# A change to a kernel

A Trainium2 kernel in raw Bass. Each change is traced through the code before it is run; then its result is given, and at the end why.

## The inputs

From the reference program:

~~~python
kernel_name = 'mk_decoder_postln_d1_seqx_r8_9555d8'
~~~

The reference program's inputs, by name, type and shape:

~~~text
x: float32 [4, 256, 256]
ctx_2048: float32 [4, 64, 256]
mask_BxS2_bk0: bool [4, 64]
L0_attn_Wq: float32 [256, 256]
L0_attn_Wk: float32 [256, 256]
L0_attn_Wv: float32 [256, 256]
L0_attn_Wo: float32 [256, 256]
L0_attn_gate: float32 [1, 16, 1, 1]
L0_xattn_norm_w: float32 [256]
L0_xattn_wq: float32 [256, 256]
L0_xattn_wk: float32 [256, 256]
L0_xattn_wv: float32 [256, 256]
L0_xattn_wo: float32 [256, 256]
L0_xattn_wg: float32 [256, 256]
L0_ffn_gate_w: float32 [64, 256]
L0_ffn_wg: float32 [64, 256, 96]
L0_ffn_wu: float32 [64, 256, 96]
L0_ffn_wd: float32 [64, 96, 256]
~~~

## The kernel

This version passes the check below. Parts that the changes do not touch are left out, as marked.

~~~python
from contextlib import ExitStack
import concourse.bass as bass
from concourse import mybir
import numpy as np
ALU = mybir.AluOpType
ACT = mybir.ActivationFunctionType
F32 = mybir.dt.float32
BF16 = mybir.dt.bfloat16
I32 = mybir.dt.int32
U8 = mybir.dt.uint8
AX = mybir.AxisListType
B, T, D = 4, 256, 256
P = 128
NT, NC = T // P, D // P
NH, HD = 16, 16
HC = NH // NC
HV = HD + 1
VW = 32
HG = P // VW
MEM = 64
E, TOPK, INNER, CAP = 64, 8, 96, 64
PAIRS = E // 2
RING = 8
LATE = 11
LATE_GRP = 4
GU_W, WD_W = 2 * 2 * NC * INNER, 2 * D
ROW = D + E
NTOK = B * T
TILES = NTOK // P
ROWS = NTOK + CAP
GRING = 6
YRING = 6
LAG = 5
CHAINS = 3
NEG = -1.0e30
GROUPS_Q = ((0, 3), (0, 2), (0, 1))
GROUPS_K = ((0, 1), (0, 1), (0, 1), (1, 2), (1, 2), (2, 3))
SPLIT_ROWS = 6 * HD
GRP = 8
W_NAMES = ("q", "k", "v", "o", "xq", "xg", "xo", "xk", "xv")
CONST = {}
# ... lines 42 to 46 left out
CONST_W = _at
PARAM_W = NH + NC
def build(nc, x_tok, x_feat, weights, router, params, ctx_feat, mask_row, mask_col, consts,
          wgu, wd, out):
    with ExitStack() as ctx:
        def sb(name, shape, dt=F32):
            return ctx.enter_context(nc.sbuf_tensor(name, shape, dt))
        def ps(name, shape, dt=F32):
            return ctx.enter_context(nc.psum_tensor(name, shape, dt))
        early = sb("early", [P, LATE * (GU_W + WD_W)])
        taken = [0]
        def carve(shape, dt=F32):
            n = int(np.prod(shape)) * (1 if dt == F32 else 2) // (1 if dt == F32 else 4)
            v = early[:, taken[0]:taken[0] + n]
            taken[0] += n
            assert taken[0] <= LATE * (GU_W + WD_W)
            names = " ".join("abcdef"[:len(shape)])
            v = v if dt == F32 else v.bitcast(dt)
            return v.rearrange(f"p ({names}) -> p {names}", **dict(zip("abcdef", shape)))
# ... lines 66 to 68 left out
        identb = sb("identb", [P, P], BF16)
# ... lines 70 to 84 left out
        memory = sb("memory", [P, NC, HC * HV])
        q_op = carve([NH, T], BF16)
        k_op = carve([NH, T], BF16)
        nmax = sb("nmax", [P, NH, NT])
        nmax_parts = sb("nmax_parts", [P, NT, 2, NH], BF16)
# ... lines 90 to 106 left out
        xn = sb("xn", [P, NT, D])
        xn_f = sb("xn_f", [P, NC, T])
        xq_f = sb("xq_f", [P, NC, T])
        ctx_sb = sb("ctx_sb", [P, NC, B, 2, MEM])
# ... lines 111 to 121 left out
        xp_t = sb("xp_t", [P, NT, NH // 2, P])
        sgate = sb("sgate", [P, NT, D])
        rsum = sb("rsum", [P, NT, NH])
        xatt = sb("xatt", [P, NT, D])
# ... lines 126 to 158 left out
        def place(p):
            if RING <= p < RING + LATE:
                return late_gu[:, p - RING], late_wd[:, p - RING]
            r = p if p < RING else (p - LATE) % RING
            return gu_sb[:, r], wd_sb[:, r]
        def loaded(p):
            if RING <= p < RING + LATE:
                g = (p - RING) // LATE_GRP
                return S["late"][g], 32 * (min((g + 1) * LATE_GRP, LATE) - g * LATE_GRP)
            n = p if p < RING else p - LATE
            return S["gu"][n % RING], 32 * (n // RING + 1)
        ACCS = 2 * CHAINS
        fin = early[:, 0:TILES * ACCS * D].rearrange("p (t f d) -> p t f d", t=TILES, f=ACCS)
        fin_base = [32 * len(range(t, PAIRS - LATE, RING)) for t in range(TILES)]
        SA = ps("SA", [P, 1024])
        SB = ps("SB", [P, 1024])
        O = ps("O", [P, 2, 512])
        M = ps("M", [P, 2, 512])
        slot = (SA, SB)
        part_d = nc.dram_tensor("part_d", [B, 2, 3, P, NC, T], BF16, kind="Internal").ap()
        row_d = nc.dram_tensor("row_d", [ROWS, ROW], F32, kind="Internal").ap()
        acc_d = [nc.dram_tensor(f"acc_d{c}", [2 * ROWS, D], F32, kind="Internal").ap() for c in range(CHAINS)]
        PER = dict(
            xf_in=16, xt_in=16, qk_mm=1, v_mm=1, rot=2, rope=2, v_ev=1, high=1, rest_r=1, mid=1, low=1, parts_out=16,
            op_in=16 * (len(GROUPS_Q) + len(GROUPS_K)), fmin=1, fexp=1, feat=1, kfeat_mm=1, kfeat_ev=1,
            mem_mm=1, memory=1, lin_mm=1, s1_mm=GRP, s1_max=GRP, nmax_hi=1, nmax_lo=1, nmax_mm=1, nmax_rows=4,
            s2_mm=GRP, s2_exp=GRP, av_mm=GRP, att_ev=2, att_mm=1, r_lin=2, r_att=2, mix=2, mixed=1, mixed_mm=1, mixed_ev=1, o_mm=1,
            res1=1, stats=4, mv=4, var=2, rstd=2, x1=2, sq=2, ssum=1, rinv=1, xn=2, xn_mm=1, xn_ev=2,
            xq_mm=1, xq_ev=1, gate_mm=1, gate_th=1, kblk=2, x_mm=2, xmax=2, xsub=2, xexp=2,
            xpt_mm=2, xpt_ev=2, xav_mm=2, rsum=2, xatt=1, xatt_mm=1, xatt_ev=1, xo_mm=1, ygate=1, res2=1,
            x2=2, x2_mm=1, x2_ev=1, lg_mm=1, lmax=1, eprob=2, top=2, tsum=1,
            trec=1, left=2, wraw=1, wrow=2, keys=2, keycol=1, keys_mm=1, keys_ev=1, first=CAP // 8, drop=CAP // 8,
            kept=1, row_out=32,
        )
        S = {n: ctx.enter_context(nc.semaphore(n)) for n in PER}
        for n in ("consts", "wqk_in", "wv_in", "w_in", "par_in", "ctx_in", "gates", "setup", "zeroed", "first_key", "vzero",
                  "zero_out", "maskf", "mbias", "xk_mm", "xk_ev", "xv_mm", "xv_ev", "xv_blk", "k_rows",
                  "slots", "tok_mm", "gt_mm", "xin", "gu_mm", "htanh",
                  "hgate", "hid", "hid_mm", "hid_ev", "wd_mm", "yw", "fadd", "fpool", "fstat", "fmv", "fvar",
                  "frstd", "fout", "stored", "passed"):
            S[n] = ctx.enter_context(nc.semaphore(n))
        S["gu"] = [ctx.enter_context(nc.semaphore(f"gu_in{r}")) for r in range(RING)]
        S["gath"] = [ctx.enter_context(nc.semaphore(f"gathered{r}")) for r in range(GRING)]
        S["late"] = [ctx.enter_context(nc.semaphore(f"late_in{r}")) for r in range(-(-LATE // LATE_GRP))]
        S["scat"] = [ctx.enter_context(nc.semaphore(f"scatter{c}")) for c in range(CHAINS)]
        SEEDED = dict(
            sync=("parts_out", "row_out"), gpsimd=("low",), scalar=("mixed_ev", "eprob"),
            vector=("x2", "xn", "feat", "nmax_lo", "drop", "kept", "ygate", "mix", "mixed", "res1", "keys_ev"),
            tensor=("x_mm", "s1_mm", "s2_mm", "av_mm", "lin_mm", "xn_mm", "gate_mm"))
        BASE = {n: 1 for names in SEEDED.values() for n in names}
        def seed(eng, names):
            for n in names:
                eng.sem_inc(S[n], 1)
        def need(eng, name, b, k=None):
            eng.wait_ge(S[name], b * PER[name] + (PER[name] if k is None else k) + BASE.get(name, 0))
            if eng is nc.sync:
                passed(eng, "passed")
        def prev(eng, name, b):
            eng.wait_ge(S[name], b * PER[name] + BASE[name])
            if eng is nc.sync:
                passed(eng, "passed")
        def passed(eng, which="passed"):
            eng.sem_inc(S[which], 1)
        def pipelined(eng, iteration):
            iteration(None, None, 0)
            iteration(0, None, 1)
            with eng.Fori(1, B - 1) as a:
                iteration(a, a - 1, a + 1)
            iteration(B - 1, B - 2, None)
            iteration(None, B - 1, None)
        def load_pair(eng, p):
            gu_p, wd_p = place(p)
            sem, _ = loaded(p)
            eng.dma_start(gu_p, wgu[p]).then_inc(sem, 16)
            eng.dma_start(wd_p, wd[p]).then_inc(sem, 16)
        block = ctx.enter_context(nc.Block())
        @block.sync
        def _(sp):
# ... lines 237 to 246 left out
            def iteration(a, b, c):
# ... lines 248 to 250 left out
                if c is not None:
# ... lines 252 to 257 left out
                    prev(sp, "s2_mm", c)
                    for op, w, groups in ((q_op, 0, GROUPS_Q), (k_op, 1, GROUPS_K)):
                        at = 0
                        for lo, hi in groups:
# ... lines 262 to 268 left out
                    if a is None:
                        sp.wait_ge(S["zeroed"], 1)
                        sp.dma_start(row_d[NTOK:ROWS, :], zeros[0:CAP, 0:ROW]).then_inc(S["zero_out"], 16)
                        for n in range(CHAINS):
                            sp.dma_start(acc_d[n].rearrange("(p r) d -> p r d", p=P),
                                         zeros[:, 0:D].unsqueeze(1).broadcast_to([P, 2 * ROWS // P, D])
                                         ).then_inc(S["zero_out"], 16)
                if a is not None and b is None:
# ... lines 277 to 320 left out
            def norm_scale(b, ln):
                need(pool, "mv", b, NT * ln)
                if ln == 2:
                    need(pool, "x1", b)
                else:
                    prev(pool, "x2", b)
                passed(pool)
                nc.gpsimd.tensor_scalar(rstd[:], mv[:, :, 1], 1e-5, None, ALU.add).then_inc(S["var"], 1)
                need(pool, "var", b, ln)
                nc.gpsimd.tensor_tensor(rstd[:], rstd[:], mhalf[:, 0:NT], ALU.pow).then_inc(S["rstd"], 1)
# ... lines 331 to 358 left out
            def gather(p):
                if p >= GRING:
                    pool.wait_ge(S["hid"], 2 * (p - GRING + 1))
                nc.gpsimd.indirect_dma_start(gath[:, p % GRING, :], None, row_d,
                                             bass.IndirectOffsetOnAxis(ap=idx_in[:, p:p + 1], axis=0)).then_inc(S["gath"][p % GRING], 16)
            def scatter(p):
                pool.wait_ge(S["yw"], p + 1)
                if p >= CHAINS:
                    pool.wait_ge(S["scat"][p % CHAINS], 16 * (p // CHAINS))
                nc.gpsimd.indirect_dma_start(acc_d[p % CHAINS], bass.IndirectOffsetOnAxis(ap=idx_out[:, p:p + 1], axis=0),
                                             yw[:, p % YRING, :], None, bounds_check=2 * ROWS - 1, oob_is_err=True,
                                             compute_op=ALU.add).then_inc(S["scat"][p % CHAINS], 16)
# ... lines 371 to 375 left out
            def final_half(t):
                pool.wait_ge(S["gu"][t], fin_base[t] + 16 * CHAINS)
                by_two = fin[:, t].rearrange("p (c h) d -> p c h d", h=2)
                nc.gpsimd.tensor_tensor(by_two[:, 1:, 0], by_two[:, 1:, 0], by_two[:, 1:, 1], ALU.add).then_inc(S["fpool"], 1)
# ... lines 380 to 389 left out
        def _(act):
# ... lines 391 to 395 left out
            act.wait_ge(S["par_in"], 16)
            nc.scalar.activation(gate_tmp[:], par[:, 0:NH], ACT.Exp, scale=-1.0).then_inc(S["gates"], 1)
            def setup():
                act.wait_ge(S["xk_mm"], 1)
                nc.scalar.activation(xk_f[:].rearrange("p c b m -> p (c b m)"), M[:, 0, :], ACT.Copy).then_inc(S["xk_ev"], 1)
                nc.scalar.activation(k_op[SPLIT_ROWS:P],
                                     con[SPLIT_ROWS:P, CONST["place_of_row"]].unsqueeze(2).broadcast_to([32, NH, T]),
                                     ACT.Copy).then_inc(S["k_rows"], 1)
                nc.scalar.activation(identb[:], ident, ACT.Copy).then_inc(S["k_rows"], 1)
            def iteration(a, b, c):
                def exp_group(g):
                    need(act, "s2_mm", a, g + 1)
                    if g >= 2:
                        need(act, "av_mm", a, g - 1)
                    nc.scalar.activation(probs[:, g % 2].rearrange("p a k t -> p (a k t)"), slot[g % 2][:], ACT.Exp,
                                         scale=HD ** -0.5).then_inc(S["s2_exp"], 1)
                def features_exp():
                    need(act, "fmin", c)
                    nc.scalar.activation(rot_a[:], rot_a[:], ACT.Exp).then_inc(S["fexp"], 1)
                def high_part():
                    need(act, "rope", c)
                    prev(act, "parts_out", c)
                    nc.scalar.activation(parts[:, :, 0], qk[:], ACT.Copy).then_inc(S["high"], 1)
                def middle_part():
                    need(act, "rest_r", c)
                    nc.scalar.activation(parts[:, :, 1], rest[:], ACT.Copy).then_inc(S["mid"], 1)
                def context_turned(t):
                    need(act, "xpt_mm", b, t + 1)
                    nc.scalar.activation(xp_t[:, t].rearrange("p j q -> p (j q)"), M[:].rearrange("p a c -> p (a c)"),
                                         ACT.Copy).then_inc(S["xpt_ev"], 1)
                def context_out():
                    need(act, "xatt_mm", b)
                    nc.scalar.activation(xatt_f[:].rearrange("p c t -> p (c t)"), M[:, 0, :], ACT.Copy).then_inc(S["xatt_ev"], 1)
                def router_rows():
                    need(act, "x2_mm", b)
                    nc.scalar.activation(x2_f[:].rearrange("p c t -> p (c t)"), M[:, 0, :], ACT.Copy).then_inc(S["x2_ev"], 1)
                def router_exp():
                    need(act, "lmax", b)
                    for t in range(NT):
                        nc.scalar.activation(eprob[:, t], M[:, 1, t * E:(t + 1) * E], ACT.Exp,
                                             bias=lmax[:, t:t + 1]).then_inc(S["eprob"], 1)
                if b is not None:
                    for t in range(NT):
                        need(act, "x1", b, t + 1)
                        nc.scalar.activation(sq[:, t], x1[:, t], ACT.Square, accum_out=ssum[:, t:t + 1]).then_inc(S["sq"], 1)
                    need(act, "xn_mm", b)
                    for n in range(NC):
                        nc.scalar.activation(xn_f[:, n], M[:, 0, n * T:(n + 1) * T], ACT.Copy,
                                             scale=par[:, NH + n:NH + n + 1]).then_inc(S["xn_ev"], 1)
                    need(act, "xq_mm", b)
                    nc.scalar.activation(xq_f[:].rearrange("p c t -> p (c t)"), M[:, 1, :], ACT.Copy).then_inc(S["xq_ev"], 1)
                    need(act, "gate_mm", b)
                    prev(act, "ygate", b)
                    nc.scalar.activation(sgate[:].rearrange("p t d -> p (t d)"), M[:, 0, :], ACT.Tanh, scale=0.5
                                         ).then_inc(S["gate_th"], 1)
                    for t in range(NT):
                        need(act, "xsub", b, t + 1)
                        nc.scalar.activation(xp[:, t], xp[:, t], ACT.Exp, scale=HD ** -0.5).then_inc(S["xexp"], 1)
                    context_turned(0)
                if a is not None:
                    need(act, "nmax_mm", a)
                    for i in range(4):
                        nc.scalar.activation(q_op[SPLIT_ROWS:P, 4 * i:4 * i + 4],
                                             SA[0:32, 0:512].bitcast(BF16)[:, 0:T].unsqueeze(1).broadcast_to([32, 4, T]),
                                             ACT.Copy).then_inc(S["nmax_rows"], 1)
                    exp_group(0)
                if b is not None:
                    context_turned(1)
                if a is not None:
                    exp_group(1)
                if c is not None:
                    high_part()
                if a is not None:
                    exp_group(2)
                if c is not None:
                    features_exp()
                if a is not None:
                    exp_group(3)
                if c is not None:
                    middle_part()
                if a is not None:
                    exp_group(4)
                if b is not None:
                    context_out()
                if a is not None:
                    exp_group(5)
                    exp_group(6)
                    exp_group(7)
                    for i in range(2):
                        need(act, "av_mm", a)
                        nc.scalar.activation(att_f[:, 2 * i:2 * i + 2].rearrange("p g t -> p (g t)"), O[:, i, :],
                                             ACT.Copy).then_inc(S["att_ev"], 1)
                if b is not None:
                    router_rows()
                if c is not None:
                    need(act, "v_mm", c)
# ... lines 492 to 499 left out
                if a is not None:
                    need(act, "mixed_mm", a)
                    nc.scalar.activation(mixed_f[:].rearrange("p c t -> p (c t)"), SB[:, 0:512], ACT.Copy).then_inc(S["mixed_ev"], 1)
                if b is not None:
                    router_exp()
            pipelined(act, iteration)
            for i in range(PAIRS + 3):
                if 1 <= i <= PAIRS:
                    p = i - 1
                    act.wait_ge(S["gu_mm"], p + 1)
                    if p >= 2:
                        act.wait_ge(S["hgate"], p - 1)
                    nc.scalar.activation(htanh[:, p % 2, :], M[:, p % 2, 0:INNER], ACT.Tanh, scale=0.5).then_inc(S["htanh"], 1)
                if 2 <= i <= PAIRS + 1:
                    p = i - 2
# ... lines 515 to 518 left out
                if i >= 3:
                    p = i - 3
                    act.wait_ge(S["wd_mm"], p + 1)
                    if p >= YRING:
                        act.wait_ge(S["scat"][(p - YRING) % CHAINS], 16 * ((p - YRING) // CHAINS + 1))
                    nc.scalar.activation(yw[:, p % YRING, :], slot[p % 2][:, 0:D], ACT.Copy, scale=0.5).then_inc(S["yw"], 1)
        @block.vector
        def _(dve):
# ... lines 527 to 529 left out
            def setup():
# ... lines 531 to 537 left out
                nc.vector.tensor_copy(maskf[:], maskc[:]).then_inc(S["maskf"], 1)
                nc.vector.tensor_scalar(mbias[:], maskr[:].unsqueeze(2).broadcast_to([1, B, HC, MEM]), -1.0, -NEG,
                                        ALU.add, ALU.mult).then_inc(S["mbias"], 1)
                dve.wait_ge(S["maskf"], 1)
                nc.vector.tensor_copy(xv_m[:, :, :, HD:HV], maskf[:].unsqueeze(2).unsqueeze(3).broadcast_to([P, B, NH, 1])
                                      ).then_inc(S["xv_ev"], 1)
                for b in range(B):
                    if b % 2 == 0:
                        dve.wait_ge(S["xv_mm"], b // 2 + 1)
                    nc.vector.tensor_scalar(xv_m[:, b, :, 0:HD],
                                            SB[:, b * D:(b + 1) * D].rearrange("p (h d) -> p h d", h=NH),
                                            maskf[:, b:b + 1], None, ALU.mult).then_inc(S["xv_ev"], 1)
                dve.wait_ge(S["xv_ev"], 1 + B)
# ... lines 551 to 555 left out
            def statistics(b, ln):
                need(dve, f"res{ln}", b)
                for t in range(NT):
                    nc.vector.bn_stats(stats[:, t], res[:, t]).then_inc(S["stats"], 1)
                need(dve, "stats", b, NT * ln)
                passed(dve, "passed")
                for t in range(NT):
                    nc.vector.bn_aggr(mv[:, t], stats[:, t]).then_inc(S["mv"], 1)
            def normalized(b, ln, dst, x_sem):
                need(dve, "mv", b, NT * ln)
                need(dve, "rstd", b, ln)
                for t in range(NT):
                    nc.vector.tensor_scalar(dst[:, t, 0:D], res[:, t], mv[:, t, 0:1], rstd[:, t:t + 1],
                                            ALU.subtract, ALU.mult).then_inc(S[x_sem], 1)
            def scores_less_max(b, t):
                need(dve, "x_mm", b, t + 1)
                sc = M[:].rearrange("p a c -> p (a c)").rearrange("p (h m) -> p h m", m=MEM)
                nc.vector.tensor_reduce(xmax[:, t], sc, AX.X, ALU.max).then_inc(S["xmax"], 1)
                need(dve, "xmax", b, t + 1)
                nc.vector.tensor_tensor(xp[:, t], sc, xmax[:, t].unsqueeze(2).broadcast_to([P, NH, MEM]),
                                        ALU.subtract).then_inc(S["xsub"], 1)
# ... lines 577 to 590 left out
            def iteration(a, b, c):
                def score_max(g):
                    need(dve, "s1_mm", a, g + 1)
                    nc.vector.tensor_reduce(nmax[:, 2 * g:2 * g + 2, :].rearrange("p h t -> p (h t)"),
                                            slot[g % 2][:].rearrange("p (n k) -> p n k", k=T), AX.X, ALU.max,
                                            negate=True).then_inc(S["s1_max"], 1)
                def rotate():
                    need(dve, "qk_mm", c)
                    prev(dve, "feat", c)
                    src = O[:].rearrange("p a (c t) -> p (a c) t", c=NC)
                    nc.vector.tensor_tensor(rot_a[:].rearrange("p a c t -> p (a c) t"), src,
                                            cos.unsqueeze(1).broadcast_to([P, 2 * NC, T]), ALU.mult).then_inc(S["rot"], 1)
                    nc.vector.tensor_tensor(rot_b[:].rearrange("p a c t -> p (a c) t"), src,
                                            sin.unsqueeze(1).broadcast_to([P, 2 * NC, T]), ALU.mult).then_inc(S["rot"], 1)
                    need(dve, "rot", c)
                    prev(dve, "low", c)
                    nc.vector.tensor_tensor(qk[:, :, 0], rot_a[:, :, 0], rot_b[:, :, 1], ALU.subtract).then_inc(S["rope"], 1)
                    nc.vector.tensor_tensor(qk[:, :, 1], rot_a[:, :, 1], rot_b[:, :, 0], ALU.add).then_inc(S["rope"], 1)
                    need(dve, "rope", c)
                    nc.vector.tensor_scalar(rot_a[:], qk[:], 0.0, None, ALU.min).then_inc(S["fmin"], 1)
                def features():
                    need(dve, "fexp", c)
                    prev(dve, "lin_mm", c)
                    nc.vector.scalar_tensor_tensor(feat[:].rearrange("p a c t -> p (a c t)"),
                                                   qk[:].rearrange("p a c t -> p (a c t)"), 0.0,
                                                   rot_a[:].rearrange("p a c t -> p (a c t)"), ALU.max, ALU.add
                                                   ).then_inc(S["feat"], 1)
                def memory_heads():
                    need(dve, "mem_mm", c)
                    nc.vector.tensor_tensor(
                        memory[:].rearrange("p c (h v) -> p c h v", v=HV),
                        O[:, 0, 0:NC * HC * HV].rearrange("p (c h v) -> p c h v", c=NC, h=HC),
                        con[:, CONST["head_of_row"]].unsqueeze(1).unsqueeze(3).broadcast_to([P, NC, HC, HV]), ALU.mult
                    ).then_inc(S["memory"], 1)
                def memory_out():
                    need(dve, "lin_mm", c)
                    lin = O[:, :, 0:NH * HV].rearrange("p t (h v) -> p t h v", v=HV)
                    nc.vector.reciprocal(r_lin[:], lin[:, :, :, HD]).then_inc(S["r_lin"], 1)
                    need(dve, "r_lin", c, 1)
                    nc.vector.tensor_tensor(r_lin[:], r_lin[:], gate_mem[:].unsqueeze(1).broadcast_to([P, NT, NH]),
                                            ALU.mult).then_inc(S["r_lin"], 1)
                    need(dve, "r_lin", c)
                    nc.vector.tensor_tensor(mix_a[:], lin[:, :, :, 0:HD], r_lin[:].unsqueeze(3).broadcast_to([P, NT, NH, HD]),
                                            ALU.mult).then_inc(S["mix"], 1)
                def context_out():
                    need(dve, "xav_mm", b)
                    xo = M[:, :, 0:NH * HV].rearrange("p t (h v) -> p t h v", v=HV)
                    nc.vector.tensor_scalar(rsum[:], xo[:, :, :, HD], 1e-30, None, ALU.max).then_inc(S["rsum"], 1)
                    need(dve, "rsum", b, 1)
                    nc.vector.reciprocal(rsum[:], rsum[:]).then_inc(S["rsum"], 1)
                    need(dve, "rsum", b)
                    nc.vector.tensor_tensor(xatt[:].rearrange("p t (h d) -> p t h d", h=NH), xo[:, :, :, 0:HD],
                                            rsum[:].unsqueeze(3).broadcast_to([P, NT, NH, HD]), ALU.mult).then_inc(S["xatt"], 1)
                def second_norm():
                    need(dve, "xo_mm", b)
                    nc.vector.scalar_tensor_tensor(ygate[:].rearrange("p t d -> p (t d)"), sgate[:].rearrange("p t d -> p (t d)"),
                                                   1.0, M[:, 1, :], ALU.add, ALU.mult).then_inc(S["ygate"], 1)
                    need(dve, "ygate", b)
                    nc.vector.scalar_tensor_tensor(res[:].rearrange("p t d -> p (t d)"), ygate[:].rearrange("p t d -> p (t d)"),
                                                   0.5, x1[:].rearrange("p t d -> p (t d)"), ALU.mult, ALU.add
                                                   ).then_inc(S["res2"], 1)
                    prev(dve, "row_out", b)
                    statistics(b, 2)
                    normalized(b, 2, row, "x2")
                def router_max():
                    need(dve, "lg_mm", b)
                    nc.vector.tensor_reduce(lmax[:], M[:, 1, 0:NT * E].rearrange("p (t e) -> p t e", e=E), AX.X, ALU.max,
                                            negate=True).then_inc(S["lmax"], 1)
# ... lines 659 to 684 left out
                def candidates():
                    need(dve, "keys_mm", b)
                    need(dve, "drop", b)
                    nc.vector.tensor_copy(cand[:, CAP:], M[0:E, 1, 256:512]).then_inc(S["keys_ev"], 1)
                def mix():
                    need(dve, "att_mm", a)
                    att = SA[:].rearrange("p (t h v) -> p t h v", t=NT, v=VW)
                    nc.vector.reciprocal(r_att[:], att[:, :, :, HD]).then_inc(S["r_att"], 1)
                    need(dve, "r_att", a, 1)
                    nc.vector.tensor_tensor(r_att[:], r_att[:], gate_att[:].unsqueeze(1).broadcast_to([P, NT, NH]),
                                            ALU.mult).then_inc(S["r_att"], 1)
                    need(dve, "r_att", a)
                    nc.vector.tensor_tensor(mix_b[:], att[:, :, :, 0:HD], r_att[:].unsqueeze(3).broadcast_to([P, NT, NH, HD]),
                                            ALU.mult).then_inc(S["mix"], 1)
                    need(dve, "mix", a)
                    nc.vector.tensor_tensor(mixed[:].rearrange("p t d -> p (t d)"), mix_a[:].rearrange("p t h d -> p (t h d)"),
                                            mix_b[:].rearrange("p t h d -> p (t h d)"), ALU.add).then_inc(S["mixed"], 1)
                if b is not None:
                    need(dve, "o_mm", b)
                    need(dve, "xt_in", b)
                    nc.vector.tensor_tensor(res[:].rearrange("p t d -> p (t d)"), SB[:, 512:1024],
                                            xt[:].rearrange("p t d -> p (t d)"), ALU.add).then_inc(S["res1"], 1)
                    statistics(b, 1)
# ... lines 708 to 719 left out
                    for g in range(2, 5):
                        score_max(g)
                if b is not None:
                    scores_less_max(b, 0)
                if a is not None:
                    score_max(5)
                if b is not None:
                    scores_less_max(b, 1)
                if a is not None:
                    for g in range(6, GRP):
                        score_max(g)
                    need(dve, "s1_max", a)
                    prev(dve, "nmax_lo", a)
                    by_t = nmax[:].rearrange("p h t -> p t h")
                    nc.vector.tensor_copy(nmax_parts[:, :, 0, :], by_t).then_inc(S["nmax_hi"], 1)
                    need(dve, "nmax_hi", a)
                    nc.vector.tensor_tensor(nmax_parts[:, :, 1, :], by_t, nmax_parts[:, :, 0, :], ALU.subtract
                                            ).then_inc(S["nmax_lo"], 1)
                if c is not None:
                    rotate()
                if b is not None:
                    dve.wait_ge(S["setup"], 4)
                    choose(b, range(CAP // 8 if c is not None else 5))
                if c is not None:
                    features()
                if b is not None:
                    context_out()
                    if c is None:
                        choose(b, range(5, CAP // 8))
                    second_norm()
                if c is not None and a is None:
                    setup()
                if a is not None:
                    mix()
                if b is not None:
                    router_max()
                if c is not None:
# ... lines 757 to 771 left out
            for e in range(2):
                r = slice(e * CAP, (e + 1) * CAP)
                src = SB[r, 0:E].rearrange("p (j e) -> p j e", e=2)[:, :, e]
                nc.vector.tensor_copy(idx_in[r], src).then_inc(S["slots"], 1)
                nc.vector.tensor_scalar(idx_out[r], src, float(e * ROWS), None, ALU.add).then_inc(S["slots"], 1)
# ... lines 777 to 809 left out
            for t in range(TILES):
# ... lines 811 to 814 left out
                nc.vector.tensor_scalar(fin[:, t, 0], fin[:, t, 0], mv[:, t % 2, 0:1], rstd[:, t % 2:t % 2 + 1],
                                        ALU.subtract, ALU.mult).then_inc(S["fout"], 1)
        @block.tensor
        def _(pe):
            seed(pe, SEEDED["tensor"])
            def mm(o, l, r, start=True, stop=True):
                return nc.tensor.matmul(o, l, r, start=start, stop=stop)
            def setup():
                pe.wait_ge(S["ctx_in"], 48)
# ... lines 824 to 829 left out
                for b in range(B):
                    for c in range(NC):
                        i = mm(SB[:, b * D:(b + 1) * D], ctx_sb[:, c, b], w_sb["xv"][:, c], c == 0, c == NC - 1)
                    if b % 2:
                        i.then_inc(S["xv_mm"], 1)
            def project(dst, wname, src):
                for o in range(NC):
                    for c in range(NC):
                        i = mm(dst[:, o * T:(o + 1) * T], w_sb[wname][:, c, o * P:(o + 1) * P], src[:, c, :], c == 0, c == NC - 1)
                return i
            def project_tok(dst, wname, src):
                for t in range(NT):
                    for c in range(NC):
                        i = mm(dst[:, t * D:(t + 1) * D], src[:, c, t * P:(t + 1) * P], w_sb[wname][:, c], c == 0, c == NC - 1)
                return i
            def turn(dst, src):
                for t in range(NT):
                    for c in range(NC):
                        i = nc.tensor.transpose(dst[:, c * T + t * P:c * T + (t + 1) * P], src[:, t, c * P:(c + 1) * P], ident)
                return i
            def iteration(a, b, c):
                def first(g):
                    if g == 0:
                        need(pe, "op_in", a)
                        prev(pe, "mix", a)
                        prev(pe, "res1", a)
                        if b is None:
                            pe.wait_ge(S["xv_ev"], 1 + B)
                    if g >= 2:
                        need(pe, "s1_max", a, g - 1)
                    for n in range(2 * NT):
                        j, t = 2 * g + n // NT, n % NT
                        i = mm(slot[g % 2][:, n * T:(n + 1) * T], q_op[0:SPLIT_ROWS, j, t * P:(t + 1) * P],
                               k_op[0:SPLIT_ROWS, j, :])
                    i.then_inc(S["s1_mm"], 1)
                def maxima_turned():
                    need(pe, "nmax_lo", a)
                    if b is None:
                        pe.wait_ge(S["k_rows"], 2)
                    for t in range(NT):
                        i = nc.tensor.transpose(SA[0:32, 0:512].bitcast(BF16)[:, t * P:(t + 1) * P],
                                                nmax_parts[:, t].rearrange("p s h -> p (s h)"), identb[:])
                    i.then_inc(S["nmax_mm"], 1)
                def second(g):
                    if g < 2:
                        need(pe, "s1_max", a)
                    else:
                        need(pe, "s2_exp", a, g - 1)
                    need(pe, "nmax_rows", a)
                    for i in range(2):
                        for k in range(NT):
                            n = i * NT + k
                            m = mm(slot[g % 2][:, n * T:(n + 1) * T], k_op[:, 2 * g + i, k * P:(k + 1) * P], q_op[:, 2 * g + i, :])
                    m.then_inc(S["s2_mm"], 1)
                def weighted(g):
                    if g == 0:
                        need(pe, "mix", a, 1)
                        if c is not None:
                            need(pe, "rot", c)
                    need(pe, "s2_exp", a, g + 1)
                    for i in range(2):
                        h = head_of(2 * g + i)
                        r, q = h % HG, h // HG
                        for k in range(NT):
                            m = mm(O[r * VW:(r + 1) * VW, q // 2, (q % 2) * T:(q % 2 + 1) * T], vaug[:, k, h, :],
                                   probs[:, g % 2, i, k, :], k == 0, k == NT - 1)
                    m.then_inc(S["av_mm"], 1)
                def queries_keys():
                    need(pe, "xf_in", c)
                    if a is not None:
                        need(pe, "mix", a, 1)
                    project(O[:, 0, :], "q", xf)
                    project(O[:, 1, :], "k", xf).then_inc(S["qk_mm"], 1)
                def values():
                    if a is not None:
                        need(pe, "att_ev", a)
                    else:
                        need(pe, "rot", c)
                        pe.wait_ge(S["wv_in"], 16)
                    project_tok(O[:, 0, :], "v", xf).then_inc(S["v_mm"], 1)
                def key_features():
                    need(pe, "feat", c)
                    if a is None:
                        pe.wait_ge(S["consts"], 16)
                    for t in range(NT):
                        for n in range(NC):
                            i = nc.tensor.transpose(O[:, 1, t * D + n * P:t * D + (n + 1) * P], feat[:, 1, n, t * P:(t + 1) * P], ident)
                    i.then_inc(S["kfeat_mm"], 1)
                def memory_products():
                    need(pe, "v_ev", c)
                    need(pe, "kfeat_ev", c)
                    for n in range(NC):
                        for t in range(NT):
                            i = mm(O[:, 0, n * HC * HV:(n + 1) * HC * HV], kfeat_tok[:, t, n * P:(n + 1) * P],
                                   vaug[:, t, n * HC:(n + 1) * HC, 0:HV], t == 0, t == NT - 1)
                    i.then_inc(S["mem_mm"], 1)
                def memory_read():
                    need(pe, "memory", c)
                    for t in range(NT):
                        for n in range(NC):
                            i = mm(O[:, t, n * HC * HV:(n + 1) * HC * HV], feat[:, 0, n, t * P:(t + 1) * P], memory[:, n])
                    i.then_inc(S["lin_mm"], 1)
                def context_scores(t):
                    need(pe, "kblk", b)
                    if t == 0:
                        need(pe, "xq_ev", b)
                        need(pe, "gate_th", b)
                    else:
                        need(pe, "xsub", b, t)
                    for n in range(NC):
                        mm(M[:, n, :], xq_f[:, n, t * P:(t + 1) * P], xk_blk[:, n], True, False)
                        i = mm(M[:, n, :], ones_row[:], mbias[:, bass.ds(b, 1)].rearrange("o b h m -> o (b h m)"), False, True)
                    i.then_inc(S["x_mm"], 1)
                def context_turned(t):
                    need(pe, "xexp", b, t + 1)
                    if t == 0:
                        need(pe, "xsub", b)
                    else:
                        need(pe, "xpt_ev", b, t)
                    for j in range(NH // 2):
                        i = nc.tensor.transpose(M[:, j // 4, (j % 4) * P:(j % 4 + 1) * P],
                                                xp[:, t, 2 * j:2 * j + 2, :].rearrange("p h m -> p (h m)"), ident)
                    i.then_inc(S["xpt_mm"], 1)
                def context_weighted(t):
                    need(pe, "xpt_ev", b)
                    for j in range(NH // 2):
                        i = mm(M[:, t, 2 * j * HV:(2 * j + 2) * HV], xp_t[:, t, j, :],
                               xv_blk[:, bass.ds(b, 1), j].rearrange("p b e v -> p (b e v)"))
                    i.then_inc(S["xav_mm"], 1)
                def context_out(step):
                    if step == 0:
                        need(pe, "xatt", b)
                        turn(M[:, 0, :], xatt).then_inc(S["xatt_mm"], 1)
                    else:
                        need(pe, "xatt_ev", b)
                        project_tok(M[:, 1, :], "xo", xatt_f).then_inc(S["xo_mm"], 1)
                def router_rows():
                    need(pe, "x2", b)
                    turn(M[:, 0, :], row).then_inc(S["x2_mm"], 1)
                def router_scores():
                    need(pe, "x2_ev", b)
                    for t in range(NT):
                        for n in range(NC):
                            i = mm(M[:, 1, t * E:(t + 1) * E], x2_f[:, n, t * P:(t + 1) * P], router_sb[:, n], n == 0, n == NC - 1)
                    i.then_inc(S["lg_mm"], 1)
                def router_keys():
                    need(pe, "keys", b)
                    passed(pe)
                    for t in range(NT):
                        i = nc.tensor.transpose(M[0:E, 1, 256 + t * P:256 + (t + 1) * P], keys[:, t], ident)
                    i.then_inc(S["keys_mm"], 1)
                if a is not None:
                    first(0)
                    first(1)
                    first(2)
                if b is not None:
                    pe.wait_ge(S["setup"], 4)
                    pe.wait_ge(S["xk_ev"], 1)
                    pe.wait_ge(S["mbias"], 1)
                    pe.wait_ge(S["xv_blk"], 2)
                    need(pe, "xn", b)
                    prev(pe, "eprob", b)
                    prev(pe, "keys_ev", b)
                    turn(M[:, 0, :], xn).then_inc(S["xn_mm"], 1)
                if a is not None:
                    first(3)
                if b is not None:
                    need(pe, "xn_ev", b)
                    project(M[:, 1, :], "xq", xn_f).then_inc(S["xq_mm"], 1)
                    project_tok(M[:, 0, :], "xg", xn_f).then_inc(S["gate_mm"], 1)
                if a is not None:
                    first(4)
                if b is not None:
                    context_scores(0)
                if a is not None:
                    first(5)
                if b is not None:
                    context_scores(1)
                if c is not None:
                    queries_keys()
                if a is not None:
                    first(6)
                    first(7)
                if b is not None:
                    context_turned(0)
                if a is not None:
                    maxima_turned()
                if b is not None:
                    context_turned(1)
                if a is not None:
                    second(0)
                    second(1)
                    weighted(0)
                if b is not None:
                    context_weighted(0)
                if a is not None:
                    second(2)
                    weighted(1)
                if b is not None:
                    context_weighted(1)
                if a is not None:
                    second(3)
                    weighted(2)
                    second(4)
                    weighted(3)
                if b is not None:
                    context_out(0)
                if a is not None:
                    second(5)
                    weighted(4)
                if b is not None:
                    context_out(1)
                if a is not None:
                    second(6)
                    weighted(5)
                    second(7)
                    weighted(6)
                    weighted(7)
                if b is not None:
                    router_rows()
                if a is not None:
                    for t in range(NT):
                        for n in range(NH // HG):
                            need(pe, "att_ev", a, n // 2 + 1)
                            i = nc.tensor.transpose(SA[:, t * 512 + n * P:t * 512 + (n + 1) * P], att_f[:, n, t * P:(t + 1) * P], ident)
                    i.then_inc(S["att_mm"], 1)
                if c is not None:
                    values()
                    key_features()
                if b is not None:
                    router_scores()
                if a is not None:
                    need(pe, "mixed", a)
                    turn(SB[:, 0:512], mixed).then_inc(S["mixed_mm"], 1)
                if c is not None:
                    memory_products()
                if a is not None:
                    need(pe, "mixed_ev", a)
                    project_tok(SB[:, 512:1024], "o", mixed_f).then_inc(S["o_mm"], 1)
                if c is not None and a is None:
                    setup()
                if c is not None:
                    memory_read()
                if b is not None:
                    router_keys()
            pe.wait_ge(S["wqk_in"], 32)
            pipelined(pe, iteration)
            pe.wait_ge(S["slots"], 4)
            nc.tensor.transpose(SB[:, 0:E], tokd[:].rearrange("e a c -> e (a c)"), ident[0:E, 0:E]).then_inc(S["tok_mm"], 1)
            pe.wait_ge(S["slots"], 8)
            for i in range(PAIRS + 3):
                if i < PAIRS:
# ... lines 1082 to 1084 left out
                    for c in range(NC):
                        m = nc.tensor.transpose(O[:, i % 2, c * P:(c + 1) * P], gath[:, i % GRING, c * P:(c + 1) * P], ident)
                    m.then_inc(S["gt_mm"], 1)
                if 1 <= i <= PAIRS:
# ... lines 1089 to 1099 left out
                if 2 <= i <= PAIRS + 1:
                    p = i - 2
                    pe.wait_ge(S["hid"], 2 * (p + 1))
                    if p >= 2:
                        pe.wait_ge(S["hid_ev"], p - 1)
                    nc.tensor.transpose(slot[p % 2][0:INNER, 512:512 + P], hid[:, p % 2, :], ident).then_inc(S["hid_mm"], 1)
                if i >= 3:
                    p = i - 3
# ... lines 1108 to 1114 left out
def head_of(j):
    return (j % NC) * HC + j // NC
_IN = ["x_tok", "x_feat", "weights", "router", "params", "ctx_feat", "mask_row", "mask_col", "consts",
       "wgu", "wd"]
def lay_out(i):
# ... lines 1120 to 1125 left out
    ws = {"q": np.asarray(i["L0_attn_Wq"])[perm].T, "k": np.asarray(i["L0_attn_Wk"])[perm].T,
          "v": np.asarray(i["L0_attn_Wv"]).T, "o": np.asarray(i["L0_attn_Wo"]).T,
          "xq": np.asarray(i["L0_xattn_wq"]).T, "xk": np.asarray(i["L0_xattn_wk"]).T, "xv": np.asarray(i["L0_xattn_wv"]).T,
          "xo": np.asarray(i["L0_xattn_wo"]).T, "xg": np.asarray(i["L0_xattn_wg"]).T}
    a["weights"] = np.stack([ws[n].reshape(NC, P, D).transpose(1, 0, 2) for n in W_NAMES])
    a["router"] = np.asarray(i["L0_ffn_gate_w"]).T.reshape(NC, P, E).transpose(1, 0, 2)
    gate = np.broadcast_to(np.asarray(i["L0_attn_gate"]).reshape(1, NH), (P, NH))
    a["params"] = np.concatenate([gate, np.asarray(i["L0_xattn_norm_w"]).reshape(NC, P).T], 1)
    c = np.asarray(i["ctx_2048"]).transpose(2, 0, 1).reshape(NC, P, B, 1, MEM).transpose(1, 0, 2, 3, 4)
    a["ctx_feat"] = np.broadcast_to(c, (P, NC, B, 2, MEM))
    m = np.asarray(i["mask_BxS2_bk0"])
    a["mask_row"] = m[None]
# ... lines 1138 to 1155 left out
def kernel(**inputs):
    import concourse.bacc as bacc
    from concourse.bass_utils import run_bass_kernel_spmd
    nc = bacc.Bacc("TRN2", target_bir_lowering=False, num_devices=1)
    arrays = lay_out(inputs)
    args = [nc.dram_tensor(n, a.shape, mybir.dt.from_np(a.dtype), kind="ExternalInput").ap() for n, a in arrays.items()]
    out = nc.dram_tensor("out", (NTOK // P, P, D), F32, kind="ExternalOutput").ap()
    build(nc, *args, out)
    r = run_bass_kernel_spmd(nc, [arrays], core_ids=[0])
    return r.results[0]["out"].reshape(B, T, D)
~~~

## The check

Each version is built for the chip and then run in the instruction-level simulator with its race detector on. The run must end, and the outputs must be finite and agree with the reference within bounds. A version can fail by a data race, a semaphore race, a deadlock, NaN or inf, wrong values, a read of memory that it has not written, or a refusal by the build. The simulator fills memory that was never written with NaN and refuses most reads of bytes that still belong to an earlier tile.

## Change 1, to the kernel above

~~~diff
--- before.py
+++ after.py
@@ -181,7 +181,7 @@
         PER = dict(
             xf_in=16, xt_in=16, qk_mm=1, v_mm=1, rot=2, rope=2, v_ev=1, high=1, rest_r=1, mid=1, low=1, parts_out=16,
             op_in=16 * (len(GROUPS_Q) + len(GROUPS_K)), fmin=1, fexp=1, feat=1, kfeat_mm=1, kfeat_ev=1,
-            mem_mm=1, memory=1, lin_mm=1, s1_mm=GRP, s1_max=GRP, nmax_hi=1, nmax_lo=1, nmax_mm=1, nmax_rows=4,
+            mem_mm=1, memory=1, lin_mm=1, s1_mm=GRP, s1_max=GRP, nmax_hi=1, nmax_lo=1, nmax_mm=1, nmax_rows=2, nmax_rows2=2,
             s2_mm=GRP, s2_exp=GRP, av_mm=GRP, att_ev=2, att_mm=1, r_lin=2, r_att=2, mix=2, mixed=1, mixed_mm=1, mixed_ev=1, o_mm=1,
             res1=1, stats=4, mv=4, var=2, rstd=2, x1=2, sq=2, ssum=1, rinv=1, xn=2, xn_mm=1, xn_ev=2,
             xq_mm=1, xq_ev=1, gate_mm=1, gate_th=1, kblk=2, x_mm=2, xmax=2, xsub=2, xexp=2,
@@ -446,7 +446,7 @@
                     nc.scalar.activation(xq_f[:].rearrange("p c t -> p (c t)"), M[:, 1, :], ACT.Copy).then_inc(S["xq_ev"], 1)
                     need(act, "gate_mm", b)
                     prev(act, "ygate", b)
-                    nc.scalar.activation(sgate[:].rearrange("p t d -> p (t d)"), M[:, 0, :], ACT.Tanh, scale=0.5
+                    nc.scalar.activation(sgate[:].rearrange("p t d -> p (t d)"), O[:, 0, :], ACT.Tanh, scale=0.5
                                          ).then_inc(S["gate_th"], 1)
                     for t in range(NT):
                         need(act, "xsub", b, t + 1)
@@ -454,14 +454,14 @@
                     context_turned(0)
                 if a is not None:
                     need(act, "nmax_mm", a)
-                    for i in range(4):
+                    for i in range(2):
                         nc.scalar.activation(q_op[SPLIT_ROWS:P, 4 * i:4 * i + 4],
-                                             SA[0:32, 0:512].bitcast(BF16)[:, 0:T].unsqueeze(1).broadcast_to([32, 4, T]),
+                                             SB[0:32, 0:512].bitcast(BF16)[:, 0:T].unsqueeze(1).broadcast_to([32, 4, T]),
                                              ACT.Copy).then_inc(S["nmax_rows"], 1)
+                if b is not None:
+                    context_turned(1)
+                if a is not None:
                     exp_group(0)
-                if b is not None:
-                    context_turned(1)
-                if a is not None:
                     exp_group(1)
                 if c is not None:
                     high_part()
@@ -735,6 +735,11 @@
                     need(dve, "nmax_hi", a)
                     nc.vector.tensor_tensor(nmax_parts[:, :, 1, :], by_t, nmax_parts[:, :, 0, :], ALU.subtract
                                             ).then_inc(S["nmax_lo"], 1)
+                    need(dve, "nmax_mm", a)
+                    for i in range(2, 4):
+                        nc.vector.tensor_copy(q_op[SPLIT_ROWS:P, 4 * i:4 * i + 4],
+                                              SB[0:32, 0:512].bitcast(BF16)[:, 0:T].unsqueeze(1).broadcast_to([32, 4, T])
+                                              ).then_inc(S["nmax_rows2"], 1)
                 if c is not None:
                     rotate()
                 if b is not None:
@@ -867,7 +872,7 @@
                     if b is None:
                         pe.wait_ge(S["k_rows"], 2)
                     for t in range(NT):
-                        i = nc.tensor.transpose(SA[0:32, 0:512].bitcast(BF16)[:, t * P:(t + 1) * P],
+                        i = nc.tensor.transpose(SB[0:32, 0:512].bitcast(BF16)[:, t * P:(t + 1) * P],
                                                 nmax_parts[:, t].rearrange("p s h -> p (s h)"), identb[:])
                     i.then_inc(S["nmax_mm"], 1)
                 def second(g):
@@ -875,7 +880,13 @@
                         need(pe, "s1_max", a)
                     else:
                         need(pe, "s2_exp", a, g - 1)
-                    need(pe, "nmax_rows", a)
+                    if g == 1:
+                        need(pe, "nmax_rows", a)
+                        need(pe, "nmax_rows2", a)
+                    elif g < 4:
+                        need(pe, "nmax_rows", a, g // 2 + 1)
+                    else:
+                        need(pe, "nmax_rows2", a, g // 2 - 1)
                     for i in range(2):
                         for k in range(NT):
                             n = i * NT + k
@@ -894,11 +905,14 @@
                             m = mm(O[r * VW:(r + 1) * VW, q // 2, (q % 2) * T:(q % 2 + 1) * T], vaug[:, k, h, :],
                                    probs[:, g % 2, i, k, :], k == 0, k == NT - 1)
                     m.then_inc(S["av_mm"], 1)
-                def queries_keys():
+                def queries():
                     need(pe, "xf_in", c)
                     if a is not None:
                         need(pe, "mix", a, 1)
+                    if b is not None:
+                        need(pe, "gate_th", b)
                     project(O[:, 0, :], "q", xf)
+                def keys_of_self():
                     project(O[:, 1, :], "k", xf).then_inc(S["qk_mm"], 1)
                 def values():
                     if a is not None:
@@ -933,7 +947,6 @@
                     need(pe, "kblk", b)
                     if t == 0:
                         need(pe, "xq_ev", b)
-                        need(pe, "gate_th", b)
                     else:
                         need(pe, "xsub", b, t)
                     for n in range(NC):
@@ -996,22 +1009,26 @@
                 if b is not None:
                     need(pe, "xn_ev", b)
                     project(M[:, 1, :], "xq", xn_f).then_inc(S["xq_mm"], 1)
-                    project_tok(M[:, 0, :], "xg", xn_f).then_inc(S["gate_mm"], 1)
                 if a is not None:
                     first(4)
                 if b is not None:
                     context_scores(0)
+                    if a is not None:
+                        need(pe, "mix", a, 1)
+                    project_tok(O[:, 0, :], "xg", xn_f).then_inc(S["gate_mm"], 1)
                 if a is not None:
                     first(5)
                 if b is not None:
                     context_scores(1)
-                if c is not None:
-                    queries_keys()
                 if a is not None:
                     first(6)
                     first(7)
+                if c is not None:
+                    queries()
                 if b is not None:
                     context_turned(0)
+                if c is not None:
+                    keys_of_self()
                 if a is not None:
                     maxima_turned()
                 if b is not None:
@@ -1019,14 +1036,15 @@
                 if a is not None:
                     second(0)
                     second(1)
+                if b is not None:
+                    context_weighted(0)
+                if a is not None:
                     weighted(0)
-                if b is not None:
-                    context_weighted(0)
-                if a is not None:
                     second(2)
+                if b is not None:
+                    context_weighted(1)
+                if a is not None:
                     weighted(1)
-                if b is not None:
-                    context_weighted(1)
                 if a is not None:
                     second(3)
                     weighted(2)
@@ -1036,23 +1054,23 @@
                     context_out(0)
                 if a is not None:
                     second(5)
+                if b is not None:
+                    context_out(1)
+                if a is not None:
                     weighted(4)
-                if b is not None:
-                    context_out(1)
-                if a is not None:
                     second(6)
                     weighted(5)
                     second(7)
                     weighted(6)
                     weighted(7)
-                if b is not None:
-                    router_rows()
                 if a is not None:
                     for t in range(NT):
                         for n in range(NH // HG):
                             need(pe, "att_ev", a, n // 2 + 1)
                             i = nc.tensor.transpose(SA[:, t * 512 + n * P:t * 512 + (n + 1) * P], att_f[:, n, t * P:(t + 1) * P], ident)
                     i.then_inc(S["att_mm"], 1)
+                if b is not None:
+                    router_rows()
                 if c is not None:
                     values()
                     key_features()
~~~

### Trace

1. The hunks in diff order.
   - PER: `nmax_rows` goes from 4 to 2, and a new semaphore `nmax_rows2=2` is added.
   - ACT gate: the Tanh reads `O[:, 0, :]` instead of `M[:, 0, :]`.
   - ACT rows: the loop shrinks to `range(2)` and reads SB instead of SA. `context_turned(1)` moves ahead of `exp_group(0)`.
   - DVE: a wait on `nmax_mm` and two copies from SB into `q_op[96:128, 8:16]` come before `rotate()`.
   - `maxima_turned` writes SB bank 0. `second(g)` gets waits that depend on g.
   - `queries_keys` is split into two functions, with a `gate_th` wait in `queries`. `context_scores(0)` loses its `gate_th` wait.
   - The xg product moves after `context_scores(0)` and targets O bank 0.
   - Further PE order changes: queries/keys, `context_weighted`, `context_out(1)`, `router_rows`.

2. Counts. `S` is built from PER, so `nmax_rows2` exists with base 0. ACT i=0,1 fills heads 0..3 and 4..7; DVE i=2,3 fills 8..11 and 12..15. second(0) reads heads 0,1 and waits rows ≥ 2a+1. second(1) reads heads 2,3 and waits for both semaphores at 2a+2. second(2) and second(3) read 4..7 with k=2. second(4) and second(5) read 8..11 with rows2 k=1. second(6) and second(7) read 12..15 with k=2. Every head is covered for a=0, 1 and 3.

3. May SB be overwritten by `maxima_turned`? SB held first(7). `need(dve, "s1_max", a)` precedes `nmax_lo`, which PE awaits, so all maxima are read by then. second(1), the next SB writer, waits for both row semaphores. second(0) writes SA, and no reader of SA remains after `s1_max`. The transposed maxima survive until both engines have copied them.

4. Operands of the new DVE copy. The input is bf16 in PSUM, partitions 0..31, which the Trainium skill's PSUM page allows for reads. The output is bf16 in SBUF at partition 96. It has one tensor input, so the two-input quadrant hazard does not arise. For WAR on `q_op`, the last old reader is PE second(7) of batch a-1, and DVE waits for the later `nmax_mm` of a. The op_in DMAs fill rows 0..95, while `SPLIT_ROWS` is 96, so the regions are disjoint.

5. Who else touches SB bank 0 while DVE copies? PE increments `nmax_mm` once. ACT runs `need(act, "nmax_mm", a)` and then two activations reading `SB[0:32, 0:512]...[:, 0:T]`. DVE runs `need(dve, "nmax_mm", a)` and then two copies reading exactly the same region. At a=0 both waits open at value 1. Neither engine waits for `nmax_rows` or `nmax_rows2`; only PE does. Between the wait and the copies DVE has nothing else, and neither does ACT.
   So an ACT read and a DVE read of one bank, in quadrant 0, are unordered. In batch 0, with b=None, ACT has little work ahead of its wait and DVE has just produced `nmax_lo`, so both are likely sitting at the wait together.
   The PSUM page of the Trainium skill says that two different engines on one bank and quadrant collide, ScalarE read against VectorE read included, with an error and wrong data. Before the change only ACT read this region. This place stays open.

6. The gate in O bank 0: what was there? For a not None, O last held lin of batch a. `need(pe, "mix", a, 1)` waits 2a+2: the seed 1, the earlier pairs 2a, and mix_a of batch a, so lin has been consumed. For iteration(None, 3, None), the last O readers are the att_ev copies of batch 3. PE waited for both of them by the end of its SA transposes.

7. Who overwrites O bank 0 before the Tanh has read it? With c and b present, `queries` has `need(pe, "gate_th", b)`. In iteration(3, 2, None) `queries` is absent. weighted(0) waits `s2_exp`, raised by exp_group(0), which ACT issues after the Tanh. The skill calls ScalarE's queue strict FIFO, so the later completion follows the Tanh. `context_turned(0)` also waits `xexp`, which is after the Tanh on ACT too. The order holds through ACT's queue.

8. `sgate` read by DVE in second_norm: the old chain was gate_th, PE, `xo_mm`. It now runs through `queries`, or with c=None through `xexp`/`xatt_ev` on ACT and then `xo_mm`. The same FIFO argument covers it.

9. M after the removed wait: `context_scores(0)` writes banks 0 and 1. Bank 0 held xn, whose reads completed at `xn_ev`, awaited before the xq product. Bank 1 held xq, and `xq_ev` is still awaited. No reader of M is uncovered.

10. Deadlock check, middle trip. DVE waits `nmax_mm` before `rotate`. PE reaches `maxima_turned` after queries (`xf_in`, `mix`, `gate_th`), context_turned(0) (`xexp`, `xsub`) and keys, all supplied by earlier DVE, ACT and SP work. ACT's gate_th needs `gate_mm`, which PE issues after context_scores(0) without waiting for ACT beyond `xq_ev`. rotate then needs `qk_mm`, already issued. No cycle appears.

11. Other moved blocks. ACT context_turned(1) needs `xpt_mm` 2, issued before second(0). PE context_weighted(0) needs both `xpt_ev`, now ahead of exp_group(0). context_out(1) needs `xatt_ev`, which follows exp_group(4). That group needs s2_mm 5 and av_mm 3, and PE has already issued second(4) and weighted(2). router_rows after att_mm: ACT does att_ev first and then awaits `x2_mm`, so the orders agree. exp_group(0) still precedes exp_group(1). Each wait is fed by an earlier instruction.

12. The split projects: `qk_mm` sits on the last key matmul, and matmuls complete in program order, so it covers the query part in bank 0. context_turned(0) in between uses M only.

13. The bodies of choose, setup and part of iteration are left out, `kblk` among them; nothing is assumed about them.

14. Weighing. Counts, head ranges, buffer reuse and the order of waits all hold. The one exposed place is step 5: ACT and DVE read SB bank 0, partitions 0..31, from the same `nmax_mm` with nothing between them. No bytes change under either reader, so values fail only if bank conflicts between reads are enforced. The PSUM rule treats such a pair as a conflict. The forecast is a PSUM bank conflict in the first trip with a=0, with a fair chance that only conflicts with a write are reported and the version passes.

Verdict before the run: it fails with a data race (chance of passing: 46 in 100).

### Result

The version failed with a data race.

~~~text
PsumBankConflict: PSUM bank conflict (core 0): Activation READ(SB) and the earlier DVE READ(SB) both use PSUM bank 2, partitions 0-31, and nothing orders them: the earlier instruction is DVE instruction #35 and engine Activation is only synchronized with DVE instructions through #33.
Prior Instruction I-1448 : DVE TensorCopy out=[dt.bfloat16@early_set+2724864:[[28160, 32], [1, 1024]]] in=[dt.bfloat16@SB_set:[[2048, 32], [0, 4], [1, 256]]]  update:S[nmax_rows2]++1
Current Instruction I-843 : ACT Activation wait:S[nmax_mm]>=1 out=[dt.bfloat16@early_set+2721792:[[28160, 32], [1, 1024]]] in=[dt.bfloat16@SB_set:[[2048, 32], [0, 4], [1, 256]], 0, 1, 0] func=ActivationFunctionType.Copy  update:S[nmax_rows]++1
~~~

## Trying a fix

Step 5 found this fault. The message's PSUM bank 2 is bank 0 of `SB`: DVE I-1448 is the copy that raises `nmax_rows2`, and Activation I-843 is the unordered copy that waits only for `nmax_mm` at 1. The DVE copies need ACT's completed `nmax_rows` pair first.

~~~diff
--- before.py
+++ after.py
@@ -737,4 +737,5 @@
                                             ).then_inc(S["nmax_lo"], 1)
                     need(dve, "nmax_mm", a)
+                    need(dve, "nmax_rows", a)
                     for i in range(2, 4):
                         nc.vector.tensor_copy(q_op[SPLIT_ROWS:P, 4 * i:4 * i + 4],
~~~

The wait at 2a+2 puts both ACT reads before both DVE reads. ACT's next `SB` read, exp_group(1), follows second(1), which already waits for `nmax_rows2`. ACT's two copies need scores and transposes supplied before DVE reaches this wait, so no cycle appears. The next `nmax_rows` increments follow the next `nmax_lo`. The remaining risk is a second fault hidden behind this one, in the moved gate or the left-out lines. Chance of passing: 86 in 100.

The patched version passed the check.

The pass confirms that completed `nmax_rows` copies before DVE's reads order the pair; the patched version was not run on a chip. The patch cures the fault. It keeps the split between the engines but gives up their overlap in `SB[0:32, 0:512]`: DVE's copies, and `rotate` behind them, now follow both ACT copies. The other hunks passed together with it, none tested alone.

## Why change 1 failed

The rule that decides is in the PSUM page of the Trainium skill: two different engines may not use one bank and quadrant at once, read against read included, although no bytes change.

In the original kernel ACT alone made these copies, out of `SA`, so the rule for two different engines did not apply between them.

A chip would be harmed when the reads overlap. The PSUM page measured ScalarE read with VectorE read as `PSUM_COLLISION`, status 1004, with mostly wrong data. This kernel on a chip: not run.

The trace in hindsight. Step 5 decided it, and the first run bore it out.

One sentence is false as worded: step 5's "Before the change only ACT read this region". The turned maxima then lay in `SA`, where ACT alone copied them, while `SB[0:32, 0:512]` was read by DVE's `score_max` and ACT's `exp_group`. The conclusion of step 5 does not rest on it. The `second(g)` thresholds in step 2, the 2a+2 in step 6, and the 5 and 3 in step 11 hold.

The first run settles the doubt left in step 14, whether "only conflicts with a write are reported": a read against a read is reported too. In the patched version the check found no second fault behind it.

Step 4's "op_in DMAs fill rows 0..95" rests partly on left-out lines. The timing remark in step 5, "likely sitting at the wait together", is a guess, and the check did not need it.

To carry over. When copies out of one PSUM region are split between ScalarE and VectorE and both start from the same semaphore, check whether they share a bank and 32-partition quadrant with no order between them. Two reads conflict there even though no data changes.
